# A change to a kernel

A Trainium2 kernel in raw Bass. Each change is traced through the code before it is run; then its result is given, and at the end why.

## The inputs

From the reference program:

~~~python
kernel_name = 'mk_vit_tower_cls_d1_tok_img512_r4_ab0b83'
~~~

The reference program's inputs, by name, type and shape:

~~~text
x: float32 [64, 3, 224, 224]
cls_tok: float32 [1, 1, 128]
L0_tok_conv_w: float32 [768, 128]
L0_tok_conv_b: float32 [128]
L0_tok_cls_token: float32 [1, 1, 128]
L0_tok_pos_embed: float32 [1, 197, 128]
L0_tok_ln1_w: float32 [4, 128]
L0_tok_ln1_b: float32 [4, 128]
L0_tok_qkv_w: float32 [4, 128, 384]
L0_tok_qkv_b: float32 [4, 384]
L0_tok_proj_w: float32 [4, 128, 128]
L0_tok_proj_b: float32 [4, 128]
L0_tok_ln2_w: float32 [4, 128]
L0_tok_ln2_b: float32 [4, 128]
L0_tok_fc1_w: float32 [4, 128, 256]
L0_tok_fc1_b: float32 [4, 256]
L0_tok_fc2_w: float32 [4, 256, 128]
L0_tok_fc2_b: float32 [4, 128]
L0_tok_norm_w: float32 [128]
L0_tok_norm_b: float32 [128]
L0_attn_Wq: float32 [128, 128]
L0_attn_Wk: float32 [128, 128]
L0_attn_Wv: float32 [128, 128]
L0_attn_Wo: float32 [128, 128]
L0_attn_pW1: float32 [64, 1]
L0_attn_pb1: float32 [64]
L0_attn_pW2: float32 [1, 64]
L0_attn_pb2: float32 [1]
L0_ffn_Wq: float32 [128, 1024]
L0_ffn_bq: float32 [1024]
L0_ffn_keys: float32 [8, 2, 64, 64]
L0_ffn_w_down: float32 [4096, 128]
L0_ffn_w_up: float32 [4096, 128]
~~~

## The kernel

This version passes the check below. Parts that the changes do not touch are left out, as marked.

~~~python
from contextlib import ExitStack
import concourse.bass as bass
from concourse import mybir
ALU = mybir.AluOpType
ACT = mybir.ActivationFunctionType
AX = mybir.AxisListType
F32 = mybir.dt.float32
DIM = 128
HEADS = 8
HD = DIM // HEADS
HID = 256
PATCHES = 196
TOK = PATCHES + 1
C = 99
W = 2 * C
KC = 3 * 16 * 16 // 128
G = 4
EPS = 1e-5
PARTS = 3
QPARTS, KPARTS = (0, 0, 0, 1, 1, 2), (0, 1, 2, 0, 1, 0)
STACK = len(QPARTS) * HD
# ... lines 22 to 25 left out
class Count:
    made = []
    def __init__(self, sem, per):
        self.sem, self.per = sem, per
        Count.made.append(self)
    def after(self, it, k):
        return it * self.per + (k + 1)
def start(nc):
    with nc.Block() as block:
        @block.gpsimd
        def _(pool):
            for count in Count.made:
                pool.sem_inc(count.sem, 1)
    Count.made.clear()
def build_tower(nc, ctx, B, DEPTH, x_in, base_in, convw_in, layer_in, h, ident):
    NG = B // G
    sb = lambda name, shape: ctx.enter_context(nc.sbuf_tensor(name, shape, F32))
    sem = lambda name: ctx.enter_context(nc.semaphore(name))
    XB = 3
    with ExitStack() as c2:
        xbuf = c2.enter_context(nc.sbuf_tensor("xbuf", [128, XB, KC, W], F32))
        convw = c2.enter_context(nc.sbuf_tensor("convw", [128, KC, DIM], F32))
        base = c2.enter_context(nc.sbuf_tensor("base", [C, 2, 2, DIM], F32))
        emb = [c2.enter_context(nc.psum_tensor(f"emb{i}", [C, 2, DIM], F32)) for i in range(2)]
# ... lines 50 to 52 left out
        block = c2.enter_context(nc.Block())
        @block.sync
        def _(sp):
            sp.wait_ge(x_pad, 1)
            sp.dma_start(convw[:], convw_in).then_inc(consts_loaded, 16)
            sp.dma_start(base[:], base_in).then_inc(consts_loaded, 16)
            for i in range(B):
                if i >= XB:
                    sp.wait_ge(emb_done, i - XB + 1)
                sp.dma_start(xbuf[:, i % XB, :, 0:PATCHES], x_in[i]).then_inc(x_loaded[i % XB], 16)
# ... lines 63 to 78 left out
            nc.vector.tensor_tensor(base[:, 0], base[:, 0], base[:, 1], ALU.add).then_inc(base_done, 1)
            dve.wait_ge(base_done, 1)
            for i in range(B):
                dve.wait_ge(emb_done, i + 1)
                nc.vector.tensor_tensor(h[:, i], emb[i % 2][:], base[:, 0], ALU.add).then_inc(emb_taken, 1)
    BF16 = mybir.dt.bfloat16
    with ExitStack() as c2:
        sb = lambda name, shape, dt=F32: c2.enter_context(nc.sbuf_tensor(name, shape, dt))
        wts = sb("wts", [128, NW])
        identb = sb("identb", [128, 128], BF16)
        stats = sb("stats", [C, G, 2, 6])
        mv = sb("mv", [C, G, 2, 2])
        rstd = sb("rstd", [C, G, 2])
        neghalf = sb("neghalf", [C, G, 2])
        z = sb("z", [C, G, 2, DIM])
        yT = sb("yT", [128, G, W])
        parts = sb("parts", [128, 2, PARTS, G, W], BF16)
        rest = sb("rest", [128, 2, 2, W])
        qs = sb("qs", [STACK + PARTS, HEADS, G, W], BF16)
        ks = sb("ks", [STACK + PARTS, HEADS, G, W], BF16)
        vaug = sb("vaug", [C, G, 2, HEADS, 32])
        negmax = sb("negmax", [C, G, 2, HEADS])
        mrest = sb("mrest", [C, 2, 2, HEADS])
        mparts = sb("mparts", [C, G, 2, PARTS, HEADS], BF16)
        mrows = sb("mrows", [PARTS * HEADS, G, W], BF16)
        probs = sb("probs", [C, 4, 2, 2, W])
        oraw = sb("oraw", [128, 2, 2, W])
        rsum = sb("rsum", [C, 2, 2, 4])
# ... lines 107 to 138 stand in the diff
        work_ready = [Count(sem(f"work_ready{b}"), len(uses) // 2) for b in range(2)]
        work_taken = [Count(sem(f"work_taken{b}"), len(uses) // 2) for b in range(2)]
        wts_loaded = sem("wts_loaded")
        filled = sem("filled")
        spare = sem("spare")
        stats_done = Count(sem("stats_done"), 2 * 2 * G)
        mv_done = Count(sem("mv_done"), 2)
        veps_done = Count(sem("veps_done"), 2)
        rstd_done = Count(sem("rstd_done"), 2)
        z_done = Count(sem("z_done"), 2 * G)
        bias_added = Count(sem("bias_added"), 2)
        high_done = Count(sem("high_done"), G)
        rest_done = Count(sem("rest_done"), G)
# ... lines 152 to 163 stand in the diff
        block = c2.enter_context(nc.Block())
        def steps(eng):
            with eng.Fori(0, DEPTH) as layer:
                eng.wait_ge(wts_loaded, layer * 16 + 16)
                eng.sem_inc(spare, 1)
                with eng.Fori(0, NG) as g:
                    yield layer * NG + g, g * G
        def upto(eng, count, it, k):
            eng.wait_ge(count.sem, count.after(it, k))
        def ready(eng, it, *use):
            b, n = place[use]
            upto(eng, work_ready[b], it, n + 1)
            return WK[b]
        def taken(eng, it, *use):
            b, n = place[use]
            upto(eng, work_taken[b], it, n + 1)
        def free(eng, it, *use):
            b, n = place[use]
            upto(eng, work_taken[b], it, n)
            return WK[b]
        def is_ready(*use):
# ... lines 185 to 190 stand in the diff
            with sp.Fori(0, DEPTH) as layer:
                for b in range(2):
                    upto(sp, work_taken[b], layer * NG, 0)
                sp.dma_start(wts[:], layer_in[layer]).then_inc(wts_loaded, 16)
                with sp.Fori(0, NG) as g:
                    it = layer * NG + g
# ... lines 197 to 204 stand in the diff
                                             flat(parts[:, t, part, 2 * a:2 * a + 2, :])).then_inc(stacked[a].sem, 16)
                    for j in range(G):
                        taken(sp, it, "max", j)
                        sp.dma_start(qs[STACK:STACK + PARTS, :, j, :],
                                     mrows[:, j, :]).then_inc(max_stacked[j].sem, 16)
        @block.tensor
        def _(pe):
            pe.wait_ge(filled, 6)
            def norm_transposed(it, n, a):
                ps = free(pe, it, f"ln{n + 1}", a)
                for j in (2 * a, 2 * a + 1):
                    upto(pe, z_done, it, n * G + j + 1)
                    for c in range(2):
                        mm = nc.tensor.transpose(ps[:, (j % 2) * W + c * C:(j % 2) * W + c * C + C], z[:, j, c, :], ident[0:C, 0:C])
                mm.then_inc(is_ready(f"ln{n + 1}", a), 1)
            def project(it, name, a, col):
                ps = free(pe, it, name, a)
                taken(pe, it, "ln1", a)
                nc.tensor.matmul(ps[:, 0:2 * W], wts[:, col:col + 128], yT[:, 2 * a:2 * a + 2, :],
                                 start=True, stop=True).then_inc(is_ready(name, a), 1)
            def project_rows(it, name, a, src, col):
                ps = free(pe, it, name, a)
                for j in (2 * a, 2 * a + 1):
                    for c in range(2):
                        n = (j % 2) * 2 + c
# ... lines 230 to 262 stand in the diff
                        hd = 4 * half + g
                        mm = nc.tensor.matmul(ps[32 * g:32 * g + 32, half * W:half * W + W], vaug[0:keys, j, kc, hd, :],
                                              probs[0:keys, hd // 2, hd % 2, kc, :], start=(kc == 0), stop=(kc == 1),
                                              skip_group_check=True)
                mm.then_inc(av_half.sem if half == 0 else is_ready("av", j, 0), 1)
            def turn(it, j):
                ps = free(pe, it, "turn", j)
                taken(pe, it, "av", j, 0)
                for qc in range(2):
                    for half in range(2):
                        n = 2 * qc + half
                        mm = nc.tensor.transpose(ps[0:C, n * 128:n * 128 + 128], oraw[:, j % 2, half, qc * C:qc * C + C], ident[:])
                mm.then_inc(is_ready("turn", j), 1)
            def turn_max(it, j):
                ps = free(pe, it, "max", j)
                upto(pe, msplit, it, 5 * j + 5)
                for qc in range(2):
                    mm = nc.tensor.transpose(ps[:].bitcast(BF16)[0:PARTS * HEADS, qc * 100:qc * 100 + C],
                                             mparts[:, j, qc].rearrange("p n h -> p (n h)"), identb[0:C, 0:C])
                mm.then_inc(is_ready("max", j), 1)
            for it, img in steps(pe):
                for step in plan:
                    what, a = step[0], step[1]
                    if what == "ln1":
                        norm_transposed(it, 0, a)
                    elif what == "q":
                        project(it, "q", a, QW)
                    elif what == "k":
# ... lines 291 to 293 left out
                    elif what == "S":
                        scores(it, a, step[2])
                    elif what == "ST":
                        scores_transposed(it, a, step[2])
                    elif what == "av":
                        attend(it, a, step[2])
                    elif what == "turn":
                        turn(it, a)
                    elif what == "max":
                        turn_max(it, a)
                    elif what == "oT":
                        ps = free(pe, it, "oT", a)
                        for j in (2 * a, 2 * a + 1):
                            taken(pe, it, "turn", j)
# ... lines 308 to 310 left out
                    elif what == "proj":
                        taken(pe, it, "oT", a)
# ... lines 313 to 315 left out
                    elif what == "f1":
                        hh = step[2]
                        ps = free(pe, it, "f1", a, hh)
                        taken(pe, it, "ln2", a)
                        nc.tensor.matmul(ps[:, 0:2 * W], wts[:, F1W + 128 * hh:F1W + 128 * hh + 128],
                                         yT[:, 2 * a:2 * a + 2, :], start=True, stop=True).then_inc(is_ready("f1", a, hh), 1)
                    elif what == "f2":
                        ps = free(pe, it, "f2", a)
                        taken(pe, it, "f1", a, 0)
                        taken(pe, it, "f1", a, 1)
                        for jj in range(2):
                            for c in range(2):
                                n = jj * 2 + c
                                for hh in range(2):
                                    mm = nc.tensor.matmul(ps[0:C, n * 128:n * 128 + 128], gT[:, a, hh, jj, c * C:c * C + C],
                                                          wts[:, F2W + 128 * hh:F2W + 128 * hh + 128],
                                                          start=(hh == 0), stop=(hh == 1))
                        mm.then_inc(is_ready("f2", a), 1)
        @block.scalar
        def _(act):
            A = nc.scalar
            def norm(it, n, a, w, b):
                ps = ready(act, it, f"ln{n}", a)
                A.activation(flat(yT[:, 2 * a:2 * a + 2, :]), ps[:, 0:2 * W], ACT.Identity,
                             scale=wts[:, w:w + 1], bias=wts[:, b:b + 1]).then_inc(is_taken(f"ln{n}", a), 1)
            for it, img in steps(act):
                for a in range(G // 2):
                    norm(it, 1, a, LN1W, LN1B)
                    for t, (name, b) in enumerate((("q", QB), ("k", KB))):
                        ps = ready(act, it, name, a)
                        if a == 0:
                            for s in stacked:
                                upto(act, s, it, 0)
                        A.activation(flat(parts[:, t, 0, 2 * a:2 * a + 2, :]), ps[:, 0:2 * W], ACT.Identity,
# ... lines 350 to 378 stand in the diff
                for a in range(G // 2):
                    norm(it, 2, a, LN2W, LN2B)
                    for hh in range(2):
                        ps = ready(act, it, "f1", a, hh)
                        A.activation(flat(gT[:, a, hh]), ps[:, 0:2 * W], ACT.Gelu,
                                     bias=wts[:, F1B + hh:F1B + hh + 1]).then_inc(is_taken("f1", a, hh), 1)
        @block.vector
        def _(dve):
            V = nc.vector
            V.memset(ks[STACK:STACK + PARTS], 1.0).then_inc(filled, 1)
            V.memset(vaug[:, :, :, :, 0:HD + 1], 1.0).then_inc(filled, 1)
            V.memset(vaug[:, :, :, :, HD + 1:32], 0.0).then_inc(filled, 1)
            V.tensor_copy(identb[:], ident[:]).then_inc(filled, 1)
            def normalise(it, img, n):
                for j in range(G):
                    for c in range(2):
                        V.bn_stats(stats[:, j, c, :], h[:, img + j, c, :]).then_inc(stats_done.sem, 1)
                for j in range(G):
                    for c in range(2):
                        upto(dve, stats_done, it, 2 * G * n + 2 * j + c + 1)
                        dve.sem_inc(spare, 1)
                        agg = V.bn_aggr(mv[:, j, c, :], stats[:, j, c, :])
                agg.then_inc(mv_done.sem, 1)
                upto(dve, rstd_done, it, n + 1)
                for j in range(G):
                    for c in range(2):
                        zz = V.tensor_scalar(z[:, j, c, :], h[:, img + j, c, :], mv[:, j, c, 0:1],
                                             rstd[:, j, c:c + 1], ALU.subtract, ALU.mult)
                    zz.then_inc(z_done.sem, 1)
            def add_to_h(it, img, name, n, a):
                if a == 0:
                    upto(dve, bias_added, it, n + 1)
                ps = ready(dve, it, name, a)
                hp = h[:, bass.ds(img + 2 * a, 2), :, :].rearrange("p i c d -> p (i c d)")
                V.tensor_tensor(hp, hp, ps[0:C, :], ALU.add).then_inc(is_taken(name, a), 1)
            for it, img in steps(dve):
                dve.sem_inc(spare, 1)
                normalise(it, img, 0)
                for a in range(G // 2):
                    pair = slice(2 * a, 2 * a + 2)
                    for t, (name, b) in enumerate((("q", QB), ("k", KB))):
                        n = 2 * a + t
                        upto(dve, high_done, it, n + 1)
                        ps = WK[place[(name, a)][0]]
                        part = lambda i: flat(parts[:, t, i, pair, :])
                        rs = flat(rest[:, t])
                        V.scalar_tensor_tensor(rs, ps[:, 0:2 * W], wts[:, b:b + 1], part(0), ALU.add, ALU.subtract
                                               ).then_inc(is_taken(name, a), 1)
                        taken(dve, it, name, a)
                        V.tensor_copy(part(1), rs).then_inc(mid_done.sem, 1)
                        upto(dve, mid_done, it, n + 1)
                        V.tensor_tensor(part(2), rs, part(1), ALU.subtract).then_inc(low_done.sem, 1)
                        upto(dve, low_done, it, n + 1)
                    ps = ready(dve, it, "v", a)
                    for jj in range(2):
                        vv = V.tensor_tensor(
                            vaug[:, 2 * a + jj, :, :, 0:HD],
                            ps[0:C, jj * 256:jj * 256 + 256].rearrange("p (n h e) -> p n h e", n=2, h=HEADS),
                            wts[0:C, VB:VB + 128].rearrange("p (n h e) -> p n h e", n=1, h=HEADS).to_broadcast([C, 2, HEADS, HD]),
                            ALU.add)
# ... lines 439 to 450 stand in the diff
                        pv = ps[0:C, :].rearrange("p (n e) -> p n e", e=32)
                        V.reciprocal(rsum[:].rearrange("p q h g -> p (q h g)"), pv[:, :, HD]).then_inc(rsum_done.sem, 1)
                        upto(dve, rsum_done, it, i + 1)
                        V.tensor_tensor(o[:, i].rearrange("p q (h e) -> p (q h) e", e=HD), pv[:, :, 0:HD],
                                        rsum[:].rearrange("p q h (g o) -> p (q h g) o", o=1).to_broadcast([C, 2 * HEADS, HD]),
                                        ALU.mult).then_inc(is_taken("turn", i), 1)
                for a in range(G // 2):
                    add_to_h(it, img, "proj", 0, a)
                taken(dve, it, "proj", G // 2 - 1)
                dve.sem_inc(spare, 1)
                normalise(it, img, 1)
                for a in range(G // 2):
                    add_to_h(it, img, "f2", 1, a)
                taken(dve, it, "f2", G // 2 - 1)
                dve.sem_inc(spare, 1)
        @block.gpsimd
        def _(pool):
            P = nc.gpsimd
            P.memset(neghalf[:], -0.5).then_inc(filled, 1)
            P.memset(rstd[:], 0.0).then_inc(filled, 1)
            pool.wait_ge(filled, 6)
            def norm(it, img, n, col):
                upto(pool, mv_done, it, n + 1)
                pool.sem_inc(spare, 1)
                P.tensor_scalar(rstd[:], mv[:, :, :, 1], EPS, None, ALU.add).then_inc(veps_done.sem, 1)
                upto(pool, veps_done, it, n + 1)
                P.tensor_tensor(rstd[:], rstd[:], neghalf[:], ALU.pow).then_inc(rstd_done.sem, 1)
                upto(pool, z_done, it, G * n + G)
                pool.sem_inc(spare, 1)
                hp = h[:, bass.ds(img, G), :, :].rearrange("p i c d -> p (i c) d")
                P.tensor_tensor(hp, hp, wts[0:C, col:col + 128].rearrange("p (n d) -> p n d", n=1)
                                .to_broadcast([C, 2 * G, DIM]), ALU.add).then_inc(bias_added.sem, 1)
# ... lines 483 to 489 stand in the diff
                             lambda: P.tensor_tensor(mrest[:, 0], m, mparts[:, j, :, 0], ALU.subtract),
                             lambda: P.tensor_copy(mparts[:, j, :, 1], mrest[:, 0]),
                             lambda: P.tensor_tensor(mrest[:, 1], mrest[:, 0], mparts[:, j, :, 1], ALU.subtract),
                             lambda: P.tensor_copy(mparts[:, j, :, 2], mrest[:, 1])]
                    for n, op in enumerate(split):
                        op().then_inc(msplit.sem, 1)
                        upto(pool, msplit, it, 5 * j + n + 1)
                norm(it, img, 1, F2B)
def build_norm(nc, B, normw_in, cls_in, h):
    with ExitStack() as ctx:
        sb = lambda name, shape: ctx.enter_context(nc.sbuf_tensor(name, shape, F32))
        sem = lambda name: ctx.enter_context(nc.semaphore(name))
        wb = sb("norm_wb", [C, 2, DIM])
        stats = sb("n_stats", [C, G, 2, 6])
        mv = sb("n_mv", [C, G, 2, 2])
        rstd = sb("n_rstd", [C, G, 2])
        neghalf = sb("n_neghalf", [C, G, 2])
        z = sb("n_z", [C, 2, G, 2, DIM])
        loaded, spare, filled, cls_stored = sem("norm_loaded"), sem("n_spare"), sem("n_filled"), sem("cls_stored")
        stats_done = Count(sem("n_stats_done"), 2 * G)
        mv_done = Count(sem("n_mv_done"), 1)
        veps_done = Count(sem("n_veps_done"), 1)
        rstd_done = Count(sem("n_rstd_done"), 1)
        z_done = Count(sem("n_z_done"), 1)
        scaled = Count(sem("n_scaled"), 1)
        shifted = Count(sem("n_shifted"), 1)
        start(nc)
        block = ctx.enter_context(nc.Block())
        @block.sync
        def _(sp):
            sp.dma_start(wb[:], normw_in).then_inc(loaded, 16)
            sp.wait_ge(shifted.sem, shifted.after(B // G, 0))
            sp.dma_start(h[C - 1:C, :, 1, :], cls_in).then_inc(cls_stored, 16)
            sp.wait_ge(cls_stored, 16)
        @block.vector
        def _(dve):
            dve.wait_ge(loaded, 16)
            with dve.Fori(0, B // G) as it:
# ... lines 528 to 531 left out
                dve.sem_inc(spare, 1)
# ... lines 533 to 550 left out
        def _(pool):
            nc.gpsimd.memset(neghalf[:], -0.5).then_inc(filled, 1)
            pool.wait_ge(filled, 1)
            with pool.Fori(0, B // G) as it:
                pool.wait_ge(mv_done.sem, mv_done.after(it, 1))
                pool.sem_inc(spare, 1)
# ... lines 557 to 560 left out
AMASK = 640
# ... lines 562 to 564 left out
def build_attention(nc, B, attw_in, h, ident):
    A = 2
    with ExitStack() as ctx:
        sb = lambda name, shape: ctx.enter_context(nc.sbuf_tensor(name, shape, F32))
        sem = lambda name: ctx.enter_context(nc.semaphore(name))
# ... lines 570 to 587 left out
        SC = [ctx.enter_context(nc.psum_tensor(f"a_SC{i}", [C, 512], F32)) for i in range(2)]
        WT = [ctx.enter_context(nc.psum_tensor(f"a_WT{i}", [C, 512], F32)) for i in range(2)]
        OT = ctx.enter_context(nc.psum_tensor("a_OT", [128, 512], F32))
        PR = ctx.enter_context(nc.psum_tensor("a_PR", [C, 512], F32))
        WK = [ctx.enter_context(nc.psum_tensor(f"a_WK{i}", [128, 512], F32)) for i in range(2)]
        uses = ["z", "q", "k", "v"]
        place = {u: (n % 2, n // 2) for n, u in enumerate(uses)}
        work_ready = [Count(sem(f"a_work_ready{b}"), 2) for b in range(2)]
        work_taken = [Count(sem(f"a_work_taken{b}"), 2) for b in range(2)]
        loaded, spare, filled = sem("a_loaded"), sem("a_spare"), sem("a_filled")
# ... lines 598 to 602 left out
        scores_ready = Count(sem("a_scores_ready"), A * HEADS)
# ... lines 604 to 616 left out
        block = ctx.enter_context(nc.Block())
        steps = lambda eng: eng.Fori(0, B // A)
        def ready(eng, it, use):
            b, n = place[use]
            eng.wait_ge(work_ready[b].sem, work_ready[b].after(it, n + 1))
            return WK[b]
        def taken(eng, it, use):
            b, n = place[use]
            eng.wait_ge(work_taken[b].sem, work_taken[b].after(it, n + 1))
        def free(eng, it, use):
            b, n = place[use]
            eng.wait_ge(work_taken[b].sem, work_taken[b].after(it, n))
            return WK[b]
        def upto(eng, count, it, k):
            eng.wait_ge(count.sem, count.after(it, k))
        @block.sync
        def _(sp):
            sp.dma_start(wts[:], attw_in).then_inc(loaded, 16)
        @block.tensor
        def _(pe):
            pe.wait_ge(loaded, 16)
            with steps(pe) as it:
# ... lines 639 to 644 left out
                taken(pe, it, "z")
# ... lines 646 to 656 left out
                taken(pe, it, "q")
                taken(pe, it, "k")
                for j in range(A):
                    for hd in range(HEADS):
# ... lines 661 to 663 left out
                        for c in range(2):
                            mm = nc.tensor.matmul(SC[u % 2][:, c * W:c * W + W], qm[:, hd, j, c * C:c * C + C],
                                                  kT[:, j, :], start=True, stop=True)
                        mm.then_inc(scores_ready.sem, 1)
                for j in range(A):
                    upto(pe, scaled, it, j + 1)
                    taken(pe, it, "v")
                    upto(pe, oT_taken, it, j)
                    def turn(hd):
# ... lines 673 to 675 left out
                        for kc in range(2):
                            for c in range(2):
                                mm = nc.tensor.transpose(WT[u % 2][:, kc * W + c * C:kc * W + c * C + C],
                                                         wgt[:, c * HEADS + hd, kc * C:kc * C + C], ident[0:C, 0:C])
                        mm.then_inc(wT_ready.sem, 1)
                    def attend(hd):
                        u = j * HEADS + hd
                        g, half = hd % 4, hd // 4
                        upto(pe, wT_taken, it, u + 1)
                        for kc in range(2):
                            mm = nc.tensor.matmul(OT[32 * g:32 * g + 32, half * W:half * W + W],
                                                  v[:, j, kc, HD * hd:HD * hd + 32], wT[:, u % 2, kc, :],
                                                  start=(kc == 0), stop=(kc == 1))
                        mm.then_inc(av_done.sem, 1)
                    turn(0)
                    for hd in range(1, HEADS):
                        turn(hd)
# ... lines 693 to 696 left out
                    for c in range(2):
                        for half in range(2):
                            mm = nc.tensor.matmul(PR[:, c * 128:c * 128 + 128], oT[:, half, c * C:c * C + C],
                                                  wts[:, AO + 128 * half:AO + 128 * half + 128],
                                                  start=(half == 0), stop=(half == 1))
                    mm.then_inc(proj_ready.sem, 1)
        @block.scalar
        def _(act):
            act.wait_ge(loaded, 16)
            with steps(act) as it:
                ps = ready(act, it, "z")
                nc.scalar.copy(zT[:].rearrange("p a w -> p (a w)"), ps[:, 0:A * W]).then_inc(work_taken[place["z"][0]].sem, 1)
                ps = ready(act, it, "q")
                for hd in range(HEADS):
                    cp = nc.scalar.activation(qm[:, hd].rearrange("p a w -> p (a w)"), ps[:, 0:A * W], ACT.Identity,
                                              scale=wts[:, AMASK + hd:AMASK + hd + 1])
                cp.then_inc(work_taken[place["q"][0]].sem, 1)
                for j in range(A):
                    for hd in range(HEADS):
                        u = j * HEADS + hd
                        upto(act, scores_ready, it, u + 1)
                        for c in range(2):
                            seg = c * HEADS + hd
                            ab = nc.scalar.activation(mag[:, j, seg, :], SC[u % 2][:, c * W:c * W + W], ACT.Abs,
                                                      accum_out=total[:, j, seg:seg + 1])
                        ab.then_inc(mag_done.sem, 1)
                for j in range(A):
                    for hd in range(HEADS):
# ... lines 725 to 728 left out
                        nc.scalar.copy(wT[:, u % 2].rearrange("p k w -> p (k w)"), WT[u % 2][:, 0:2 * W]).then_inc(wT_taken.sem, 1)
# ... lines 730 to 732 left out
                    nc.scalar.copy(oT[:].rearrange("p k w -> p (k w)"), OT[:, 0:2 * W]).then_inc(oT_taken.sem, 1)
        @block.vector
        def _(dve):
            nc.vector.memset(v[:], 0.0).then_inc(filled, 1)
            dve.wait_ge(filled, 2)
            with steps(dve) as it:
# ... lines 739 to 742 left out
                dve.sem_inc(spare, 1)
# ... lines 744 to 753 left out
                ps = ready(dve, it, "k")
                nc.vector.tensor_copy(kT[:].rearrange("p a w -> p (a w)"), ps[:, 0:A * W]).then_inc(work_taken[place["k"][0]].sem, 1)
                ps = ready(dve, it, "v")
                nc.vector.tensor_copy(v[:, :, :, 0:DIM].rearrange("p a c d -> p (a c) d"),
                                      ps[0:C, :].rearrange("p (n d) -> p n d", d=DIM)).then_inc(work_taken[place["v"][0]].sem, 1)
                for j in range(A):
# ... lines 760 to 764 left out
                    dve.sem_inc(spare, 1)
                    for r in range(3):
# ... lines 767 to 773 left out
                        dve.sem_inc(spare, 1)
# ... lines 775 to 778 left out
                        dve.sem_inc(spare, 1)
                        src = lf
                    steps_ = [
                        lambda: nc.vector.tensor_reduce(small[:, 0:1, :].rearrange("p o s -> p (o s)"), top[:, :, 0:TOPK], axis=AX.X, op=ALU.add),
# ... lines 783 to 791 left out
                    for n, step in enumerate(steps_):
# ... lines 793 to 802 left out
        def _(pool):
            nc.gpsimd.memset(neghalf[:], -0.5).then_inc(filled, 1)
            pool.wait_ge(filled, 2)
            with steps(pool) as it:
                upto(pool, mv_done, it, 1)
                pool.sem_inc(spare, 1)
# ... lines 809 to 821 left out
def build_ffn(nc, B, ffnq_in, ffnk_in, ffnb_in, iota_in, wdown_in, wup_in, h, ident):
    BF16 = mybir.dt.bfloat16
    U32 = mybir.dt.uint32
    R = SEG * TK
    units = []
    for g, (t0, t1) in enumerate(GROUPS):
        for t in range(t0, t1, UNIT):
            units.append((g, t, min(t + UNIT, t1)))
    per_group = [sum(1 for u in units if u[0] == g) for g in range(len(GROUPS))]
    with ExitStack() as ctx:
        sb = lambda name, shape, dt=F32: ctx.enter_context(nc.sbuf_tensor(name, shape, dt))
        sem = lambda name: ctx.enter_context(nc.semaphore(name))
        bank = lambda name: ctx.enter_context(nc.psum_tensor(name, [128, 512], F32))
# ... lines 835 to 873 left out
        place = {u: (n % 2, n // 2) for n, u in enumerate(uses)}
        work_ready = [Count(sem(f"f_work_ready{b}"), 3) for b in range(2)]
        work_taken = [Count(sem(f"f_work_taken{b}"), 3) for b in range(2)]
        loaded, big_loaded, spare, filled = sem("f_loaded"), sem("f_big_loaded"), sem("f_spare"), sem("f_filled")
# ... lines 878 to 885 left out
        exp_done = Count(sem("f_exp_done"), 1)
# ... lines 887 to 899 left out
        def upto(eng, count, it, k):
            eng.wait_ge(count.sem, count.after(it, k))
        def ready(eng, it, use):
            b, n = place[use]
            upto(eng, work_ready[b], it, n + 1)
            return WK[b]
        def taken(eng, it, use):
            b, n = place[use]
            upto(eng, work_taken[b], it, n + 1)
        def free(eng, it, use):
            b, n = place[use]
            upto(eng, work_taken[b], it, n)
            return WK[b]
        with ExitStack() as c2:
            qt = c2.enter_context(nc.sbuf_tensor("f_qt", [FK, 2 * HEADS, DIM], F32))
            kt = c2.enter_context(nc.sbuf_tensor("f_kt", [FK, 2 * HEADS, FK], F32))
            bt = c2.enter_context(nc.sbuf_tensor("f_bt", [FK, 2 * HEADS, C], F32))
            numbers = c2.enter_context(nc.sbuf_tensor("f_numbers", [128, 128], F32))
            block = c2.enter_context(nc.Block())
            @block.sync
            def _(sp):
                sp.dma_start(qt[:], ffnq_in).then_inc(loaded, 16)
                sp.dma_start(kt[:], ffnk_in).then_inc(loaded, 16)
                sp.dma_start(bt[:], ffnb_in).then_inc(loaded, 16)
                sp.dma_start(numbers[:], iota_in).then_inc(big_loaded, 16)
                sp.dma_start(wd[:], wdown_in).then_inc(big_loaded, 16)
                sp.dma_start(wu[:], wup_in).then_inc(big_loaded, 16)
# ... lines 927 to 955 left out
        block = ctx.enter_context(nc.Block())
        @block.tensor
        def _(pe):
            pe.wait_ge(big_loaded, 48)
            with pe.Fori(0, B) as it:
# ... lines 961 to 965 left out
                taken(pe, it, "z")
# ... lines 967 to 983 left out
                for u, (g, t0, t1) in enumerate(units):
# ... lines 985 to 1010 left out
        def _(act):
            with act.Fori(0, B) as it:
                ps = ready(act, it, "z")
                nc.scalar.copy(zT[:], ps[:, 0:W]).then_inc(work_taken[place["z"][0]].sem, 1)
# ... lines 1015 to 1021 left out
                nc.scalar.activation(ex[:, 1], ex[:, 0], ACT.Exp).then_inc(exp_done.sem, 1)
                upto(act, out_ready, it, 1)
                nc.scalar.copy(outT[:], OT[:, 0:W]).then_inc(out_taken.sem, 1)
        @block.vector
        def _(dve):
# ... lines 1027 to 1029 left out
            with dve.Fori(0, B) as it:
                n_step = [0]
                def then(ins):
# ... lines 1033 to 1035 left out
                    dve.sem_inc(spare, 1)
# ... lines 1037 to 1039 left out
                dve.sem_inc(spare, 1)
# ... lines 1041 to 1047 left out
                for n in range(4):
                    c, f = n // 2, n % 2
                    ps = ready(dve, it, f"s{n}")
                    V.tensor_tensor(sc[:, c, 4 * f:4 * f + 4].rearrange("p h s k -> p (h s k)"), ps[0:C, :],
                                    bc[:, 512 * f:512 * f + 512], ALU.add).then_inc(work_taken[place[f"s{n}"][0]].sem, 1)
                taken(dve, it, "s2")
                taken(dve, it, "s3")
                dve.sem_inc(spare, 1)
# ... lines 1056 to 1076 left out
                for side in range(2):
                    for a in range(TK):
                        last = V.scalar_tensor_tensor(pick[:, side, :, :, a], rankf[:, side], float(a),
# ... lines 1080 to 1082 left out
                then(V.tensor_reduce(got[:].rearrange("p d s k -> p (d s k)"), pick.rearrange("p d s k a -> p (d s k) a"),
                                     axis=AX.X, op=ALU.add))
# ... lines 1085 to 1089 left out
                V.scalar_tensor_tensor(cols[:, 0, :], gotf[:, 0, :], float(FK), got[:, 0].rearrange("p s k -> p (s k)"),
                                       ALU.mult, ALU.add)
                upto(dve, exp_done, it, 1)
                then(V.tensor_reduce(esum[:, 0, :], ex[:, 1], axis=AX.X, op=ALU.add))
# ... lines 1094 to 1097 left out
                ps = ready(dve, it, "idx")
# ... lines 1099 to 1105 left out
                taken(dve, it, "idx")
# ... lines 1107 to 1120 left out
                def weigh(g):
                    if g == 0:
                        upto(dve, inner_taken, it, 16)
                    for u, (gu, t0, t1) in enumerate(units):
# ... lines 1125 to 1141 left out
                dve.sem_inc(spare, 1)
# ... lines 1143 to 1145 left out
        def _(pool):
            nc.gpsimd.memset(neghalf[:], -0.5).then_inc(filled, 1)
            pool.wait_ge(filled, 3)
            with pool.Fori(0, B) as it:
                upto(pool, mv_done, it, 1)
                pool.sem_inc(spare, 1)
# ... lines 1152 to 1154 left out
def build(nc, B, DEPTH, x_in, base_in, convw_in, layer_in, ident_in, normw_in, cls_in, attw_in, ffnq_in, ffnk_in, ffnb_in, iota_in, wdown_in, wup_in, out, stage=9):
    with ExitStack() as ctx:
        h = ctx.enter_context(nc.sbuf_tensor("h", [C, B, 2, DIM], F32))
        ident = ctx.enter_context(nc.sbuf_tensor("ident", [128, 128], F32))
        ident_loaded = ctx.enter_context(nc.semaphore("ident_loaded"))
        with nc.Block() as block:
            @block.sync
            def _(sp):
                sp.dma_start(ident[:], ident_in).then_inc(ident_loaded, 16)
                sp.wait_ge(ident_loaded, 16)
        with ExitStack() as c2:
            build_tower(nc, c2, B, DEPTH, x_in, base_in, convw_in, layer_in, h, ident)
# ... lines 1167 to 1171 left out
        with ExitStack() as c2:
            stored = c2.enter_context(nc.semaphore("stored"))
            block = c2.enter_context(nc.Block())
            @block.sync
            def _(sp):
                first = 2 + C
                sp.dma_start(out[:, 2:first].rearrange("b p d -> p b d"), h[:, :, 0, :]).then_inc(stored, 16)
                sp.dma_start(out[:, first:W].rearrange("b p d -> p b d"), h[0:W - first, :, 1, :]).then_inc(stored, 16)
                for slot, row in ((C - 2, 1), (C - 1, 0)):
                    sp.dma_start(out[:, row:row + 1].rearrange("b p d -> p b d"), h[slot:slot + 1, :, 1, :]).then_inc(stored, 16)
                sp.wait_ge(stored, 64)
def lay_out(inputs, B):
# ... lines 1184 to 1199 left out
    by_dim = np.arange(DIM).reshape(HEADS, HD).T.reshape(-1)
# ... lines 1201 to 1218 left out
    for hd in range(HEADS):
        gr, half = hd % 4, hd // 4
        at[32 * gr:32 * gr + HD, AO + 128 * half:AO + 128 * half + 128] = a("Wo").T[HD * hd:HD * hd + HD]
        at[HD * hd:HD * hd + HD, AMASK + hd] = 2.0
# ... lines 1223 to 1244 left out
~~~

## The check

Each version is built for the chip and then run in the instruction-level simulator with its race detector on. The run must end, and the outputs must be finite and agree with the reference within bounds. A version can fail by a data race, a semaphore race, a deadlock, NaN or inf, wrong values, a read of memory that it has not written, or a refusal by the build. The simulator fills memory that was never written with NaN and refuses most reads of bytes that still belong to an earlier tile.

## Change 1, to the kernel above

~~~diff
--- before.py
+++ after.py
@@ -107,32 +107,34 @@
         o = sb("o", [C, G, 2, DIM])
         oT = sb("oT", [128, G, W])
         gT = sb("gT", [128, G // 2, 2, 2, W])
-        SC = [c2.enter_context(nc.psum_tensor(f"SC{i}", [C, 512], F32)) for i in range(2)]
-        ST = [c2.enter_context(nc.psum_tensor(f"ST{i}", [C, 2, 512], F32)) for i in range(2)]
+        PAIR = [c2.enter_context(nc.psum_tensor(f"PAIR{i}", [C, 2, 512], F32)) for i in range(3)]
         WK = [c2.enter_context(nc.psum_tensor(f"WK{i}", [128, 512], F32)) for i in range(2)]
         LAG = 2
         plan = []
         for a in range(G // 2):
             plan += [("ln1", a), ("q", a), ("k", a), ("v", a)]
         for j in range(G + LAG + 1):
+            i = j - LAG
             for p in range(4):
                 if j < G:
-                    plan += [("S", j, 2 * p), ("S", j, 2 * p + 1)]
-                if LAG <= j < G + LAG:
-                    plan.append(("ST", j - LAG, p))
-                    if p == 2:
-                        plan.append(("av", j - LAG, 0))
-                if p == 1 and j >= LAG + 1:
-                    plan.append(("turn", j - LAG - 1))
-            if j < G:
-                plan.append(("max", j))
-            if LAG <= j < G + LAG:
-                plan.append(("av", j - LAG, 1))
+                    plan.append(("S", j, p))
+                if 0 <= i < G:
+                    plan.append(("ST", i, p))
+                if p == 0 and 0 <= i - 1:
+                    plan.append(("av", i - 1, 1))
+                if p == 1 and 1 <= j <= G:
+                    plan.append(("max", j - 1))
+                if p == 2 and 0 <= i < G:
+                    plan.append(("av", i, 0))
+                if p == 3 and 0 <= i - 1:
+                    plan.append(("turn", i - 1))
         for a in range(G // 2):
             plan += [("oT", a), ("proj", a)]
         for a in range(G // 2):
             plan += [("ln2", a), ("f1", a, 0), ("f1", a, 1)]
         plan += [("f2", a) for a in range(G // 2)]
+        paired = [u for u in plan if u[0] in ("S", "ST")]
+        seat = {u: (n % 3, n // 3) for n, u in enumerate(paired)}
         uses = [u for u in plan if u[0] not in ("S", "ST") and not (u[0] == "av" and u[2] == 1)]
         assert len(uses) % 2 == 0
         place = {u: (n % 2, n // 2) for n, u in enumerate(uses)}
@@ -152,12 +154,10 @@
         mid_done = Count(sem("mid_done"), G)
         low_done = Count(sem("low_done"), G)
         stacked = [Count(sem(f"stacked{a}"), 16 * 2 * len(QPARTS)) for a in range(G // 2)]
-        scores_ready = Count(sem("scores_ready"), G * HEADS)
-        max_done = Count(sem("max_done"), G * HEADS)
+        pair_ready = [Count(sem(f"pair_ready{b}"), len(paired[b::3])) for b in range(3)]
+        pair_taken = [Count(sem(f"pair_taken{b}"), len(paired[b::3])) for b in range(3)]
         msplit = Count(sem("msplit"), G * 5)
         max_stacked = [Count(sem(f"max_stacked{j}"), 16) for j in range(G)]
-        st_ready = Count(sem("st_ready"), G * 4)
-        exp_done = Count(sem("exp_done"), G * 4)
         av_half = Count(sem("av_half"), G)
         rsum_done = Count(sem("rsum_done"), G)
         start(nc)
@@ -185,6 +185,17 @@
             return work_ready[place[use][0]].sem
         def is_taken(*use):
             return work_taken[place[use][0]].sem
+        def seat_ready(eng, it, *use):
+            b, n = seat[use]
+            upto(eng, pair_ready[b], it, n + 1)
+            return PAIR[b]
+        def seat_taken(eng, it, *use):
+            b, n = seat[use]
+            upto(eng, pair_taken[b], it, n + 1)
+        def seat_free(eng, it, *use):
+            b, n = seat[use]
+            upto(eng, pair_taken[b], it, n)
+            return PAIR[b]
         flat = lambda t: t.rearrange("p a b -> p (a b)")
         @block.sync
         def _(sp):
@@ -197,8 +208,8 @@
                     for a in range(G // 2):
                         upto(sp, low_done, it, 2 * a + 2)
                         upto(sp, mid_done, it, 2 * a + 2)
-                        upto(sp, st_ready, it, 0)
-                        upto(sp, scores_ready, it, 0)
+                        for b in range(3):
+                            upto(sp, pair_ready[b], it, 0)
                         for t, (dst, which) in enumerate(((qs, QPARTS), (ks, KPARTS))):
                             for r, part in enumerate(which):
                                 sp.dma_start(dst[HD * r:HD * r + HD, :, 2 * a:2 * a + 2, :].rearrange("d h j w -> d h (j w)"),
@@ -230,33 +241,32 @@
                         mm = nc.tensor.matmul(ps[0:C, n * 128:n * 128 + 128], src[:, j, c * C:c * C + C],
                                               wts[:, col:col + 128], start=True, stop=True)
                 mm.then_inc(is_ready(name, a), 1)
-            def scores(it, j, hd):
-                u = j * HEADS + hd
-                if hd == 0 and j % 2 == 0:
+            def scores(it, j, p):
+                if p == 0 and j % 2 == 0:
                     upto(pe, stacked[j // 2], it, stacked[j // 2].per)
-                upto(pe, max_done, it, u - 1 if u >= 2 else 0)
-                for qc in range(2):
-                    mm = nc.tensor.matmul(SC[u % 2][:, qc * W:qc * W + W], qs[0:STACK, hd, j, qc * C:qc * C + C],
-                                          ks[0:STACK, hd, j, :], start=True, stop=True)
-                mm.then_inc(scores_ready.sem, 1)
+                ps = seat_free(pe, it, "S", j, p)
+                for hh in range(2):
+                    for qc in range(2):
+                        mm = nc.tensor.matmul(ps[:, hh, qc * W:qc * W + W], qs[0:STACK, 2 * p + hh, j, qc * C:qc * C + C],
+                                              ks[0:STACK, 2 * p + hh, j, :], start=True, stop=True)
+                mm.then_inc(pair_ready[seat["S", j, p][0]].sem, 1)
             def scores_transposed(it, j, p):
-                u = j * 4 + p
-                upto(pe, exp_done, it, u - 1 if u >= 2 else 0)
                 if p == 0:
                     upto(pe, max_stacked[j], it, 16)
+                ps = seat_free(pe, it, "ST", j, p)
                 for hh in range(2):
-                    hd = 2 * p + hh
                     for kc in range(2):
-                        mm = nc.tensor.matmul(ST[u % 2][:, hh, kc * W:kc * W + W], ks[:, hd, j, kc * C:kc * C + C],
-                                              qs[:, hd, j, :], start=True, stop=True)
-                mm.then_inc(st_ready.sem, 1)
+                        mm = nc.tensor.matmul(ps[:, hh, kc * W:kc * W + W], ks[:, 2 * p + hh, j, kc * C:kc * C + C],
+                                              qs[:, 2 * p + hh, j, :], start=True, stop=True)
+                mm.then_inc(pair_ready[seat["ST", j, p][0]].sem, 1)
             def attend(it, j, half):
                 if half == 0:
                     free(pe, it, "av", j, 0)
                     if j % 2 == 0:
                         taken(pe, it, "v", j // 2)
                 ps = WK[place[("av", j, 0)][0]]
-                upto(pe, exp_done, it, 4 * j + 2 * half + 2)
+                seat_taken(pe, it, "ST", j, 2 * half)
+                seat_taken(pe, it, "ST", j, 2 * half + 1)
                 for kc in range(2):
                     keys = C if kc == 0 else TOK - C
                     for g in range(4):
@@ -350,29 +360,29 @@
                                      bias=wts[:, b:b + 1]).then_inc(high_done.sem, 1)
                 for j in range(G + LAG + 1):
                     i = j - LAG
-                    if 0 <= i < G:
-                        for p in range(4):
-                            u = 4 * i + p
-                            upto(act, st_ready, it, u + 1)
+                    for p in range(4):
+                        if 0 <= i < G:
+                            ps = seat_ready(act, it, "ST", i, p)
                             if i >= 1 and p == 0:
                                 upto(act, av_half, it, i)
                             if i >= 1 and p == 2:
                                 ready(act, it, "av", i - 1, 0)
-                            A.activation(probs[:, p].rearrange("p h k w -> p h (k w)"), ST[u % 2][:, :, 0:2 * W], ACT.Exp,
-                                         scale=float(HD) ** -0.5).then_inc(exp_done.sem, 1)
-                    if j < G:
-                        ps = ready(act, it, "max", j)
-                        if j == 0:
-                            for s in max_stacked:
-                                upto(act, s, it, 0)
-                        A.copy(mrows[:, j].rearrange("p (q w) -> p q w", q=2),
-                               ps[:].bitcast(BF16)[0:PARTS * HEADS, 0:200].rearrange("p (q w) -> p q w", q=2)[:, :, 0:C]
-                               ).then_inc(is_taken("max", j), 1)
-                    if 0 <= i < G:
-                        ps = ready(act, it, "av", i, 0)
-                        if i >= 2:
-                            ready(act, it, "turn", i - 2)
-                        A.copy(oraw[:, i % 2].rearrange("p h w -> p (h w)"), ps[:, 0:2 * W]).then_inc(is_taken("av", i, 0), 1)
+                            A.activation(probs[:, p].rearrange("p h k w -> p h (k w)"), ps[:, :, 0:2 * W], ACT.Exp,
+                                         scale=float(HD) ** -0.5).then_inc(pair_taken[seat["ST", i, p][0]].sem, 1)
+                        if p == 0 and 0 <= i - 1:
+                            ps = ready(act, it, "av", i - 1, 0)
+                            if i >= 3:
+                                ready(act, it, "turn", i - 3)
+                            A.copy(oraw[:, (i - 1) % 2].rearrange("p h w -> p (h w)"), ps[:, 0:2 * W]
+                                   ).then_inc(is_taken("av", i - 1, 0), 1)
+                        if p == 1 and 1 <= j <= G:
+                            ps = ready(act, it, "max", j - 1)
+                            if j == 1:
+                                for s in max_stacked:
+                                    upto(act, s, it, 0)
+                            A.copy(mrows[:, j - 1].rearrange("p (q w) -> p q w", q=2),
+                                   ps[:].bitcast(BF16)[0:PARTS * HEADS, 0:200].rearrange("p (q w) -> p q w", q=2)[:, :, 0:C]
+                                   ).then_inc(is_taken("max", j - 1), 1)
                 for a in range(G // 2):
                     ps = ready(act, it, "oT", a)
                     A.copy(flat(oT[:, 2 * a:2 * a + 2, :]), ps[:, 0:2 * W]).then_inc(is_taken("oT", a), 1)
@@ -439,12 +449,11 @@
                     vv.then_inc(is_taken("v", a), 1)
                 for j in range(G + LAG + 1):
                     if j < G:
-                        for hd in range(HEADS):
-                            u = j * HEADS + hd
-                            upto(dve, scores_ready, it, u + 1)
-                            V.tensor_reduce(negmax[:, j, :, hd:hd + 1],
-                                            SC[u % 2][:, 0:2 * W].rearrange("p (q k) -> p q k", q=2)[:, :, 0:TOK],
-                                            axis=AX.X, op=ALU.max, negate=True).then_inc(max_done.sem, 1)
+                        for p in range(4):
+                            ps = seat_ready(dve, it, "S", j, p)
+                            V.tensor_reduce(negmax[:, j, :, 2 * p:2 * p + 2].rearrange("p q h -> p h q"),
+                                            ps[:, :, 0:2 * W].rearrange("p h (q k) -> p h q k", q=2)[:, :, :, 0:TOK],
+                                            axis=AX.X, op=ALU.max, negate=True).then_inc(pair_taken[seat["S", j, p][0]].sem, 1)
                     i = j - LAG - 1
                     if 0 <= i < G:
                         ps = ready(dve, it, "turn", i)
@@ -483,7 +492,8 @@
             for it, img in steps(pool):
                 norm(it, img, 0, PB)
                 for j in range(G):
-                    upto(pool, max_done, it, HEADS * (j + 1))
+                    for p in range(1, 4):
+                        seat_taken(pool, it, "S", j, p)
                     pool.sem_inc(spare, 1)
                     m = negmax[:, j]
                     split = [lambda: P.tensor_copy(mparts[:, j, :, 0], m),
~~~

### Trace

1. The diff, hunk by hunk.
 - PSUM: SC (2 tensors) and ST (2 tensors of two banks) become three PAIR tensors `[C, 2, 512]`.
 - Plan: "S" now covers a head pair; "max", "av" half 1 and "turn" move; new `paired` and `seat`.
 - Semaphores: four Counts go, and `pair_ready`/`pair_taken` arrive, three of each.
 - Helpers `seat_ready`, `seat_taken`, `seat_free`.
 - Sync: the reuse wait for qs/ks is now on three `pair_ready`.
 - PE: `scores` and `scores_transposed` change their waits and outputs, `attend` its waits.
 - Scalar: the orders of exp, av copy and max copy change.
 - Vector: one `tensor_reduce` per head pair.
 - Pool: it waits on the pairs p = 1..3.

2. PSUM space. A `[C, 2, 512]` F32 tensor is 4 KiB per partition, two banks. Three take 6 banks and WK takes 2, which makes 8. Before: 2 + 4 + 2 = 8. It fits exactly. The emb tensors belong to the earlier ExitStack.

3. The plan by hand, with G=4, LAG=2, j=0..6.
 - j=0: S00..S03.
 - j=1: S10, S11, max0, S12, S13.
 - j=2: S20 ST00, S21 ST01 max1, S22 ST02 av00, S23 ST03.
 - j=3: S30 ST10 av(0,1), S31 ST11 max2, S32 ST12 av10, S33 ST13 turn0.
 - j=4: ST20 av(1,1), ST21 max3, ST22 av20, ST23 turn1.
 - j=5: ST30 av(2,1), ST31, ST32 av30, ST33 turn2.
 - j=6: av(3,1), turn3.
 The one-sided test `0 <= i - 1` reaches i-1=3 at most, so no index passes G. Each step occurs once.

4. Counts. `paired` has 32 entries, so the seats hold 11, 11 and 10, which equal `len(paired[b::3])`. `uses` is 8 + 12 + 4 + 6 + 2 = 32, even, 16 per bank. All Counts are made before `start(nc)`, which adds 1 to each. For seat use n, free waits it*per+n+1: the initial 1 plus n earlier takes. Consistent.

5. Can one increment stand in for another on `pair_taken[b]`, which Vector (S) and Scalar (ST) both raise? The next use of a seat is written only after `seat_free` saw the previous take, and its consumer waits on `pair_ready`. Takes are therefore chained one by one. `pair_ready` is raised by PE alone, whose matmuls complete in program order as the Trainium skill's tensor engine page states. No ambiguity.

6. WK places in the middle: max0 b0, max1 b1, av00 b0, max2 b1, av10 b0, turn0 b1, max3 b0, av20 b1, turn1 b0, av30 b1, turn2 b0, turn3 b1. An av holds its bank from half 0 to half 1. While av00 is open nothing else is turned into b0. While av10 (b0) is open, turn0 uses b1. While av20 (b1) is open, turn1 uses b0. While av30 (b1) is open, turn2 uses b0. No intruder. Half 1's start clears the bits of half 0's columns, but half 0 is complete by then and no addition to it follows.

7. Does Pool miss S(j,0) by waiting only for p=1,2,3? Seats: S00 n0 and S03 n3 are both b0. S10 n4 and S13 n7 are both b1. S20 n8 and S23 n14 are both b2. S30 n16 and S33 n22 are both b1. The wait for p=3 is on the same semaphore at a higher count, so p=0's increment is included. All eight heads of negmax are covered.

8. The reduce. Input `ps[:, :, 0:2 * W]` becomes [99, 2, 2, 198] cut to 197 keys, steps 512, 198, 1. Output `negmax[:, j, :, 2p:2p+2]` as "p h q" is [99, 2, 2], steps 1 and 8. Both run h then q, matching the matmul columns `ps[:, hh, qc * W:...]`. Three free dims, one PSUM input, fp32 output in SBUF. The read spans two banks; the Trainium skill's advanced details say one instruction may read several PSUM banks. Each matmul stays in bank hh with 396 of 512 columns used. Column 197 of each block is written by the matmul and skipped by the reduce. Legal, and values unchanged.

9. probs reuse. Scalar at (i, 0) waits `av_half` for i-1, which covers pairs 0 and 1; at (i, 2) it waits the full av i-1, covering pairs 2 and 3. PE's `attend` waits for both ST takes that it reads, on their own seats: half 0 reads hd//2 = 0, 1 and half 1 reads 2, 3. Closed in both directions.

10. oraw reuse. The copy of image i-1 goes to `oraw[(i - 1) % 2]`. At i=3 (image 2, slot 0) it waits turn 0; at i=4 (image 3, slot 1) it waits turn 1. For images 0 and 1 the last readers are turns 2 and 3 of the previous trip, and Scalar has since waited for oT, which PE issues after those turns. Ordered.

11. Deadlock? Scalar's order at j=3: exp ST10, copy av0, exp ST11, copy max2, exp ST12, ST13. PE's order: S30, ST10, av(0,1), S31, ST11, max2, S32, ST12, av10, S33, ST13, turn0.
 - av(0,1) needs ST02 and ST03 taken, which is j=2 work.
 - S32 (n20, b2) needs ST10 (n17); ST12 (n21) needs S31, by Vector; S33 (n22) needs ST11.
 - max2 needs msplit, which needs S23 taken, and its WK bank needs max1 copied.
 - At j=4, max3 needs av1 copied; Scalar does that after ST20, and PE has issued av(1,1) before max3.
 - At j=5, av30 needs av20 copied after ST30; at j=6, turn3 needs av30 copied, with av(3,1) issued first.
 Vector reduces S30..S33 before turn0, as PE issues them. ST00 needs max_stacked[0]: max0 is on PE at j=1, copied by Scalar at j=1, then sent by sync. ST30 needs max3, issued at j=4. No cycle.

12. Reuse over trips. Sync waits all three `pair_ready` at it*per+1, meaning every S and ST read of qs/ks in earlier trips is complete; its later max DMAs inherit that. Those DMAs write partitions 96..98, which S does not read. mrows: at j == 1, before the first copy, all `max_stacked` are awaited. mparts: Pool's new write follows S takes of this trip, which follow PE's transposes of the last. negmax: Vector's write follows PE's S, and PE waited msplit of the last trip.

13. Weighing. Every suspicion closed on printed waits. The riskiest new access is Pool's read of negmax heads 0 and 1 without a wait for p=0; it is closed by `for p in range(1, 4)` with p=0 and p=3 sharing a seat. Two unequal `per` values remain, and each Count carries its own. The forecast is a pass; the residual doubt is the 3-free-dim reduce input and anything in unseen lines.

Verdict before the run: it passes the check (chance of passing: 91 in 100).

### Result

The version failed with a data race.

~~~text
RaceCondition: Single-core race (core 0)
WRITE(rsum) without proper synchronization with prior op READ(rsum) which is DVE instruction #132, but this WRITE is only synchronized with DVE instructions through #131.
Prior Instruction I-2382 : DVE TensorTensor wait:S[rsum_done]>=R[DVE_tmp_2284] out=[dt.float32@o_set+512:[[1024, 99], [1, 256]]] in=[dt.float32@WK0_set:[[512, 99], [32, 16], [1, 16]], dt.float32@rsum_set:[[16, 99], [1, 16], [0, 16]]] op=AluOpType.mult  update:S[work_taken0]++1
Current Instruction I-2384 : DVE Reciprocal wait:S[work_ready1]>=R[DVE_tmp_2377] out=[dt.float32@rsum_set:[[16, 99], [1, 16]]] in=[dt.float32@WK1_set+16:[[512, 99], [32, 16]]]  update:S[rsum_done]++1
~~~

## Trying a fix

A Reciprocal overwrites `rsum` while the earlier TensorTensor (DVE #132) may still read it; the Reciprocal is ordered only through #131. The reader raises `work_taken0` and the writer waited on `work_ready1`. Numbering `uses` from the new plan gives turn2 as use 18 (bank 0) and turn3 as use 19 (bank 1). PE's `free` for turn3 waits only for av30, use 17, copied by Scalar, so nothing carries turn2's multiply back to Vector. The old plan put turns 2 and 3 at uses 17 and 19, one bank, whose `free` covered it. The moved `plan.append(("turn", i - 1))` set this off. Turn1 is covered through av20, turn2 through bank 0, the next trip through oT. Vector must wait for its previous multiply explicitly, independently of bank parity.

~~~diff
--- before.py
+++ after.py
@@ -457,4 +457,6 @@
                     i = j - LAG - 1
                     if 0 <= i < G:
+                        if i > 0:
+                            taken(dve, it, "turn", i - 1)
                         ps = ready(dve, it, "turn", i)
                         pv = ps[0:C, :].rearrange("p (n e) -> p n e", e=32)
~~~

Before each Reciprocal after the first, Vector now waits for the increment of the multiply that last read `rsum`. That multiply is earlier on the same engine, so no cycle arises. The next raise of each bank's `work_taken` follows PE's `free`, or Vector's own wait, so the count stays unambiguous. No semaphore, count or memory is added. The remaining risk is a fault later in the tower or in a later trip that this race hid. Chance of passing: 90 in 100.

The patched version passed the check.

The run confirms that the reported race is gone and that no other fault shows in the check; the patched version was not run on a chip. The patch cures the fault. In turns 1 and 2 the wait repeats an order already there, and only in turn 3 is it new. A second `rsum` slot, or the same `taken` in PE's `turn`, would be another place to mend.

## Why change 1 failed

The checker lets a Vector instruction overwrite a buffer only after a wait or an explicit drain that proves the buffer's last reader complete, even when that reader is on Vector too; that it holds within Vector comes from the message. Before the change the bank rotation of the WK uses supplied that proof. On a chip, the Trainium skill's VectorE page measures a same-engine read-after-write without a semaphore as unsafe; whether this write-after-read does harm is unclear.

The trace in hindsight. No step visited `rsum`. Step 6 had the deciding places, "turn2 b0, turn3 b1", and they hold, but it asked only whether another use intruded on an open av bank. Steps 9, 10 and 12 took `probs`, `oraw`, qs/ks, `mrows`, `mparts` and `negmax`, and left out this single buffer rewritten per image. Step 13's "Every suspicion closed on printed waits" thus covered a list with a gap.

The printed `upto(dve, rsum_done, it, i + 1)` may look like cover, but it waits for the reciprocal only, not for the multiply that reads `rsum`.

To carry over. When a change reorders a plan whose positions assign PSUM banks, recompute which earlier use each `free` waits for, and check every SBUF buffer, here `rsum`, whose reuse, by one engine or by two, was ordered only through that bank rotation.
